# Earlier start of the TensorE row gather: reordered start-up staging, node splitting and first-super schedule across SP, PE and DVE

A Trainium2 kernel in raw Bass, reviewed for correctness before it was run.

## The reference

~~~python
import numpy as np
import jax
import jax.numpy as jnp
def _softmax(x, axis=-1):
    return jax.nn.softmax(x, axis=axis)
def _gelu(x):
    return jax.nn.gelu(x, approximate=True)
def _silu(x):
    return jax.nn.silu(x)
def _sigmoid(x):
    return jax.nn.sigmoid(x)
def _layernorm(x, axis=-1, eps=1e-05):
    m = jnp.mean(x, axis=axis, keepdims=True)
    v = jnp.var(x, axis=axis, keepdims=True)
    return (x - m) / jnp.sqrt(v + eps)
def _scatter_add(tgt, idx, src, axis=0):
    return tgt.at[idx].add(src)
def _segment_sum(src, seg, n):
    return jax.ops.segment_sum(src, seg, n)
kernel_name = 'mk_gnn_resnorm_d1_gnn_r8_71a1ea'
def setup_inputs(seed: int=0):
    np.random.seed(seed)
    _w = jnp.asarray
    def _rec_inputs():
        import jax
        import jax.numpy as jnp
        _gk = jax.random.key(seed)
        x = 0.0001712 + 1 * jax.random.normal(jax.random.fold_in(_gk, 1), (12500, 16), jnp.float32)
        src = jax.random.randint(jax.random.fold_in(_gk, 2), (400000,), 0, 12500, jnp.int32)
        dst = jnp.minimum((12500 * jax.random.uniform(jax.random.fold_in(_gk, 3), (400000,)) ** 2.0).astype(jnp.int32), 99999)
        _o = jnp.argsort(dst, stable=True)
        src = src[_o]
        dst = dst[_o]
        edge_attr_13 = 2.91757e-06 + 0.999892 * jax.random.normal(jax.random.fold_in(_gk, 12), (400000, 13), jnp.float32)
        return (x, src, dst, edge_attr_13)
    x, src, dst, edge_attr_13 = _rec_inputs()
    def _L0_gnn_setup():
        import jax, jax.numpy as jnp
        import numpy as np
        N = 6250
        E = 100000
        NC = 16
        FDIM = 13
        HID = 32
        NREPEATS = 2
        def _gru_cell(x, h, w_ih, w_hh, b_ih, b_hh):
            gi = x @ w_ih.T + b_ih
            gh = h @ w_hh.T + b_hh
            i_r, i_z, i_n = jnp.split(gi, 3, axis=1)
            h_r, h_z, h_n = jnp.split(gh, 3, axis=1)
            r = jax.nn.sigmoid(i_r + h_r)
            z = jax.nn.sigmoid(i_z + h_z)
            n = jnp.tanh(i_n + r * h_n)
            return (1.0 - z) * n + z * h
        key = jax.random.key(seed)
        ks = jax.random.split(key, 10)
        hx = jax.random.normal(ks[0], (N, NC), dtype=jnp.float32)
        edgefeats = jax.random.normal(ks[1], (E, FDIM), dtype=jnp.float32)
        edge_src = jax.random.randint(ks[2], (E,), 0, N, dtype=jnp.int32)
        edge_dst = jax.random.randint(ks[3], (E,), 0, N, dtype=jnp.int32)
        fnet_w1 = jax.random.normal(ks[4], (FDIM, HID), dtype=jnp.float32) * (1.0 / np.sqrt(FDIM))
        fnet_b1 = jnp.zeros((HID,), dtype=jnp.float32)
        fnet_w2 = jax.random.normal(ks[5], (HID, NC * NC), dtype=jnp.float32) * (0.1 / np.sqrt(HID))
        fnet_b2 = jnp.zeros((NC * NC,), dtype=jnp.float32)
        gru_w_ih = jax.random.normal(ks[6], (3 * NC, NC), dtype=jnp.float32) * (1.0 / np.sqrt(NC))
        gru_w_hh = jax.random.normal(ks[7], (3 * NC, NC), dtype=jnp.float32) * (1.0 / np.sqrt(NC))
        gru_b_ih = jnp.zeros((3 * NC,), dtype=jnp.float32)
        gru_b_hh = jnp.zeros((3 * NC,), dtype=jnp.float32)
        return {'hx': hx, 'edgefeats': edgefeats, 'edge_src': edge_src, 'edge_dst': edge_dst, 'fnet_w1': fnet_w1, 'fnet_b1': fnet_b1, 'fnet_w2': fnet_w2, 'fnet_b2': fnet_b2, 'gru_w_ih': gru_w_ih, 'gru_w_hh': gru_w_hh, 'gru_b_ih': gru_b_ih, 'gru_b_hh': gru_b_hh}
    _L0_gnn_all = _L0_gnn_setup()
    _L0_gnn_in = {k: v for k, v in _L0_gnn_all.items() if k in ('fnet_w1', 'fnet_b1', 'fnet_w2', 'fnet_b2', 'gru_w_ih', 'gru_w_hh', 'gru_b_ih', 'gru_b_hh')}
    del _L0_gnn_all
    return {'x': x, 'src': src, 'dst': dst, 'edge_attr_13': edge_attr_13, 'L0_gnn_fnet_w1': _L0_gnn_in['fnet_w1'], 'L0_gnn_fnet_b1': _L0_gnn_in['fnet_b1'], 'L0_gnn_fnet_w2': _L0_gnn_in['fnet_w2'], 'L0_gnn_fnet_b2': _L0_gnn_in['fnet_b2'], 'L0_gnn_gru_w_ih': _L0_gnn_in['gru_w_ih'], 'L0_gnn_gru_w_hh': _L0_gnn_in['gru_w_hh'], 'L0_gnn_gru_b_ih': _L0_gnn_in['gru_b_ih'], 'L0_gnn_gru_b_hh': _L0_gnn_in['gru_b_hh']}
def reference(x, src, dst, edge_attr_13, L0_gnn_fnet_w1, L0_gnn_fnet_b1, L0_gnn_fnet_w2, L0_gnn_fnet_b2, L0_gnn_gru_w_ih, L0_gnn_gru_w_hh, L0_gnn_gru_b_ih, L0_gnn_gru_b_hh):
    import jax
    import jax.numpy as jnp
    def _L0_gnn_ref(hx, edgefeats, edge_src, edge_dst, fnet_w1, fnet_b1, fnet_w2, fnet_b2, gru_w_ih, gru_w_hh, gru_b_ih, gru_b_hh):
        import jax, jax.numpy as jnp
        import numpy as np
        N = 6250
        E = 100000
        NC = 16
        FDIM = 13
        HID = 32
        NREPEATS = 2
        def _gru_cell(x, h, w_ih, w_hh, b_ih, b_hh):
            gi = x @ w_ih.T + b_ih
            gh = h @ w_hh.T + b_hh
            i_r, i_z, i_n = jnp.split(gi, 3, axis=1)
            h_r, h_z, h_n = jnp.split(gh, 3, axis=1)
            r = jax.nn.sigmoid(i_r + h_r)
            z = jax.nn.sigmoid(i_z + h_z)
            n = jnp.tanh(i_n + r * h_n)
            return (1.0 - z) * n + z * h
        n_nodes, nc = hx.shape
        w = jax.nn.relu(edgefeats @ fnet_w1 + fnet_b1) @ fnet_w2 + fnet_b2
        W = w.reshape(-1, nc, nc)
        deg = jax.ops.segment_sum(jnp.ones((edge_dst.shape[0],), hx.dtype), edge_dst, num_segments=n_nodes)
        inv_deg = 1.0 / jnp.maximum(deg, 1.0)
        for _ in range(NREPEATS):
            xj = hx[edge_src]
            m = jnp.einsum('ei,eio->eo', xj, W)
            agg = jax.ops.segment_sum(m, edge_dst, num_segments=n_nodes)
            agg = agg * inv_deg[:, None]
            hx = _gru_cell(agg, hx, gru_w_ih, gru_w_hh, gru_b_ih, gru_b_hh)
        return hx
    x = _layernorm(x + _L0_gnn_ref(x, edge_attr_13, src, dst, L0_gnn_fnet_w1, L0_gnn_fnet_b1, L0_gnn_fnet_w2, L0_gnn_fnet_b2, L0_gnn_gru_w_ih, L0_gnn_gru_w_hh, L0_gnn_gru_b_ih, L0_gnn_gru_b_hh), axis=-1)
    return x
_drawn_inputs = setup_inputs
def setup_inputs(seed=0):
    import zlib
    import numpy as np
    out = dict(_drawn_inputs(seed))
    spreads = {'L0_gnn_fnet_b1': (0.0, 2.0),
     'L0_gnn_fnet_b2': (0.0, 0.1),
     'L0_gnn_gru_b_ih': (0.0, 0.1),
     'L0_gnn_gru_b_hh': (0.0, 0.1)}
    factors = {'edge_attr_13': 3.022, 'L0_gnn_fnet_w1': 3.017}
    for name, (base, spread) in spreads.items():
        noise = np.random.default_rng([zlib.crc32(name.encode()), seed]).standard_normal(out[name].shape)
        drawn = base * np.exp(spread * noise) if base else spread * noise
        out[name] = jnp.asarray(drawn.astype(out[name].dtype))
    for name, factor in factors.items():
        out[name] = (out[name] * factor).astype(out[name].dtype)
    return out
~~~

## The kernel before

This version passed the check below.

Parts that the change does not touch are left out, as marked.

~~~python
from contextlib import ExitStack
import concourse.bass as bass
from concourse import mybir
P = 128
BANK = 512
F32 = mybir.dt.float32
I32 = mybir.dt.int32
U32 = mybir.dt.uint32
ALU = mybir.AluOpType
ACT = mybir.ActivationFunctionType
AX_X = mybir.AxisListType.X
WIN = 10
SPAN = 144
XWIN = 64
TPB = 16
BPS = 4
TPS = TPB * BPS
HT = BPS * 2
HPS = TPS // HT
TSETS = 2
TQ = TPB // TSETS
STEPS_OF = HPS // TSETS
BPR = 2
GROUPS = 8
CNT = 32
SPLIT = 3
AHEAD = 2 * BPS
CHUNK = 12
LN_EPS = 1e-5
BY_PE = ((3, 3, 3, 3, 3, 3, 3, 3), (3, 3, 3, 4, 3, 3, 3, 4))
LEAD = 4
DUO = 2
DUOS = TQ // DUO
ROW32 = 32
LOOP_PAIRS = 7
GT = [max(r[k] for r in BY_PE) for k in range(HPS)]
TG = sum(GT)
SOURCES = [max(GT[k] for k in range(m, HPS, 2)) for m in range(2)]
SLOTS = max(GT)
PICKED = 2560
PARTS = 2
LOW_BITS = 12
AR = 28
KB = 4
WHOLE = 3
TAIL = 64
CUT = 320
SIDE = 64
# ... lines 49 to 53 left out
def gnn_program(nc, x, x_t, src_tiles, src_pe_rows, src_pe_cols, dst_rows, dst_tiles, ef_t, w1_diag, w2_io, w2_oi,
                gates, gate_b, mix_w, out):
    N, C = x.shape
    NSUP = dst_rows.shape[0]
    SE = TPS * P
    EFR = ef_t.shape[1]
    HA = w2_oi.shape[0]
    HID = HA - 1
    WC = C * C
    CA = C + 1
    EDGE_TILES = 3125
    NBLK = NSUP * BPS
    NR = NBLK // BPR
    TPR = TPB * BPR
    NT = NSUP * TPS
    PAIRS = NSUP // 2
    FILL_ROWS = ROW32 - DUO * WIN
    HEAD = P * WHOLE * AR
    TAIL_FULL = (N - HEAD) // AR
    ROUNDS = 2
    NS, RP, JN = 4, 98, 4
    GW = RP * JN
    GN = NS * GW
    HALF = GW // 2
    DEG_ROWS = GROUPS * NS * 2
    RJ = NS * JN
    LAST_P = (N - (GROUPS - 1) * GN - (NS - 1) * GW) // JN
    ZW = 218
# ... lines 82 to 87 left out
    def is_real(s, at):
        return not isinstance(s, int) or s * TPS + (at % BPS) * TPB + at // BPS < EDGE_TILES
    def ring(rnd, i, par):
        whole = rnd * NSUP + par
        return whole % 2, i + (whole // 2 + 1)
    def pool_places(rnd, s, k):
        made = 0 if isinstance(s, int) and s == 0 else BY_PE[rnd][k]
        return [at for at in range(k * HT, (k + 1) * HT - made) if is_real(s, at)]
    def landed(rnd, i, par, k):
# ... lines 97 to 100 left out
        first = len(pool_places(rnd, 0, k)) - usual if par == 0 else 0
        last = len(pool_places(rnd, NSUP - 1, k)) - usual if isinstance(i, int) and i == PAIRS else 0
        return i * (16 * usual) + 16 * (earlier + usual + first + last)
    def keys_use(rnd, i, par):
# ... lines 105 to 113 left out
    table2 = nc.dram_tensor("h_rows", [GROUPS * GN, C], F32, kind="Internal").ap()
    meta_d = nc.dram_tensor("meta_d", [2, NBLK], I32, kind="Internal").ap()
    base_d = nc.dram_tensor("base_d", [NR, TPR], F32, kind="Internal").ap()
    low_d = nc.dram_tensor("low_d", [NR, BPR], F32, kind="Internal").ap()
    key_d = nc.dram_tensor("key_d", [NSUP, TG * P], I16, kind="Internal").ap()
    h_d = nc.dram_tensor("h_d", [NSUP, P, TPS * HA], F32, kind="Internal").ap()
    shift_d = nc.dram_tensor("shift_d", [TQ, NR, 2 * BPR], F32, kind="Internal").ap()
    with ExitStack() as ctx:
        def sb(name, shape, dt=F32):
            return ctx.enter_context(nc.sbuf_tensor(name, shape, dt))
        def ps(name, shape):
            return ctx.enter_context(nc.psum_tensor(name, shape, F32))
        def sem(name):
            return ctx.enter_context(nc.semaphore(name))
# ... lines 128 to 147 left out
        perm = sb("perm", [NR, TQ, 2 * BPR])
        meta_w = sb("meta_w", [NR, 2, BPR], I32)
        meta = sb("meta", [1, 2 * NBLK + NSUP], I32)
        idx = sb("idx", [P, 2, TPS], I32)
        ef = sb("ef", [EFR, 2, HPS, P])
        h_sb = sb("h_sb", [P, 2, TPS, HA])
# ... lines 154 to 158 left out
        pev = shared[:, 0:C * TPB * WIN].rearrange("p (i t n) -> p i t n", i=C, n=WIN)
        near_tmp, far_tmp = (shared[:, lo:lo + CHUNK * TPB] for lo in (PICKED + 3 * C * AR, PICKED + 3 * C * AR + CHUNK * TPB))
        picked = shared[:, PICKED:PICKED + SLOTS * C * AR].rearrange("p (m c a) -> p m c a", m=SLOTS, a=AR)
        agg_sb = sb("agg_sb", [P, TSETS, DUOS, ROW32])
# ... lines 163 to 177 left out
        keys = sb("keys", [P, 2, TG * P], I16)
        at_pe = sb("at_pe", [P, NSUP * TG], I16)
        parts = sb("parts", [P, WHOLE * PARTS + 1, AR * C], F32R)
        src_hot = [sb(f"src_hot{m}", [P, KB, SOURCES[m] * P], F32R) for m in range(2)]
        neg_key = sb("neg_key", [P, KB])
        at_hot = sb("at_hot", [P, TG, AR])
        stat_all = sb("stat_all", [P, 2, GROUPS, RJ])
        dst_nat = acc_all[:, 0:TPR * P].bitcast(I32)
        rest = acc_all[0:NR, (2 * TPR + 32) * P:(2 * TPR + 32) * P + 5 * TPR]
        lo_hi = rest[:, 0:2 * TPR].rearrange("s (k t) -> s k t", k=2)
        over, far = (rest[:, m * TPR:(m + 1) * TPR] for m in (2, 3))
        far_i = rest[:, 4 * TPR:5 * TPR].bitcast(I32)
        stat = stat_all[0:RP]
        low_b = stat_all[:].rearrange("p k q j -> p (k q j)")[:, 0:NBLK]
        base_b = mh[:]
        dst_sb = rel[:].bitcast(I32)
        counts = ef[:].rearrange("r a k e -> r (a k e)")
        deg_two = counts[0:DEG_ROWS, 0:2 * HALF].rearrange("k (m w) -> k m w", m=2)
# ... lines 196 to 208 left out
        tail_part = parts[:, PARTS * WHOLE]
        key_row, src_col, key_col = (
            acc_all[0:p, (TPR + m) * P:(TPR + m) * P + w] for p, m, w in
            ((2 * NSUP, 20, TG * P // 2), (P, 36, NSUP * TG), (P, 48, NSUP * TG)))
        whole_row = fan[:].rearrange("p k a b c -> p (k a b c)")[0:2 * NSUP, 0:TG * P // 2]
        whole_col = acc_all[:, (TPR + 20) * P:(TPR + 20) * P + NSUP * TG]
        key_out = src_row.bitcast(I16)[:, 0:TG * P // 2]
        rz_q = spare[:, 0:4 * GW].rearrange("p (k m w) -> p k m w", k=2, m=2)
# ... lines 217 to 238 left out
        I_R, I_Z, I_N, H_R, H_Z, H_N = range(6)
# ... lines 240 to 272 left out
        s_src = sem("s_src")
        s_src_col = sem("s_src_col")
        s_staged = sem("s_staged")
        s_key = sem("s_key")
        s_key_d = sem("s_key_d")
        s_keys = [sem(f"s_keys{k}") for k in range(2)]
        s_node = sem("s_node")
        s_parts = sem("s_parts")
        s_at_hot = sem("s_at_hot")
        s_src_far = sem("s_src_far")
# ... lines 283 to 339 left out
        NET_LOADS = 2 + BPS
        LANES = ((0, WIN), (WIN, WIN), (2 * WIN, WIN), (3 * WIN, ROW32 - 3 * WIN))
        LANE_LOADS = len(LANES) * DUOS - 1
        GRU_LOADS = 3
        SIDES = 3 * NS
        SIDE_FROM, SIDE_EACH = 2, 2
        FILLED_NET = 1
        FILLED_TAIL = 2
        NODE_LOADS = (5, 3)
# ... lines 349 to 371 left out
        def for_supers(eng, emit, many=1):
# ... lines 373 to 381 left out
            emit(PAIRS, 0)
        def is_first(i, par):
            return isinstance(i, int) and i == 0 and par == 0
        def is_last(i):
            return isinstance(i, int) and i == PAIRS
        def wait_pos(eng, s, value):
            if not (isinstance(value, int) and value <= 0):
                eng.wait_ge(s, value)
        @block.sync
        def _(sp):
# ... lines 392 to 406 left out
                                     .to_broadcast([many, NSUP * 2 * BPS])).then_inc(s_slot, 16)
                sp.dma_start(gate_w[:], gates).then_inc(s_gru, 16)
                sp.dma_start(bias[:], gate_b).then_inc(s_gru, 16)
                sp.dma_start(mix[:], mix_w).then_inc(s_gru, 16)
            for rnd in range(ROUNDS):
                def emit(i, par, rnd=rnd):
                    sup = 2 * i + par
                    done = rnd * NSUP + sup - 1
                    buf, _ = ring(rnd, i, par)
                    wait_pos(sp, s_super, done)
                    sp.dma_start(idx[:, buf, :], src_tiles[bass.ds(sup * P, P), :]).then_inc(s_idx[buf], 16)
                    if is_last(i) and rnd == 0:
                        sp.dma_start(h_of, x_t).then_inc(s_mh, 16)
                    if is_first(i, par) and rnd == 0:
                        sp.dma_start(src_row.bitcast(I32), src_pe_rows).then_inc(s_src, 16)
                        sp.wait_ge(s_dst_nat, 16)
                    if rnd == 0:
                        if is_first(i, par):
                            sp.dma_start(ef[:, buf], ef_t[bass.ds(sup, 1)].rearrange("a r k e -> r (a k) e")).then_inc(
                                s_ef[buf], 16)
                        if not is_last(i):
                            wait_pos(sp, s_h, sup * HPS)
                            sp.dma_start(ef[:, 1 - buf], ef_t[bass.ds(sup + 1, 1)].rearrange("a r k e -> r (a k) e")).then_inc(
                                s_ef[1 - buf], 16)
                    if is_first(i, par) and rnd == 0:
                        sp.dma_start(head_f[0],
                                     x[0:HEAD, :].rearrange("(p n) c -> p (n c)", p=P)).then_inc(s_node, 16)
                        sp.wait_ge(s_fill, FILLED_TAIL)
                        for lo in (0, TAIL):
                            sp.dma_start(tail_f[0][lo:lo + TAIL_FULL, :],
                                         x[HEAD:HEAD + TAIL_FULL * AR, :].rearrange("(p n) c -> p (n c)", n=AR)).then_inc(
                                             s_node, 16)
                            sp.dma_start(tail_f[0][lo + TAIL_FULL:lo + TAIL_FULL + 1, 0:(N - HEAD - TAIL_FULL * AR) * C],
                                         x[HEAD + TAIL_FULL * AR:N, :].rearrange("(p n) c -> p (n c)", p=1)).then_inc(
                                             s_node, 16)
                        sp.dma_start(src_col.bitcast(I32), src_pe_cols).then_inc(s_src_col, 16)
                        sp.wait_ge(s_key, 1)
                        sp.dma_start(key_d.rearrange("s (h w) -> (s h) w", h=2), key_out).then_inc(s_key_d, 16)
                        sp.wait_ge(s_key_d, 16)
                    if not is_last(i):
                        wait_pos(sp, s_src_hot, pe_total(rnd) if is_first(i, par) else pe_count(rnd, sup, 0))
                        if is_first(i, par) and rnd > 0:
                            sp.wait_ge(s_rz_sum, NS * rnd)
                        sp.dma_start(keys[:, 1 - buf, :],
                                     key_d[bass.ds(sup + 1, 1), :].to_broadcast([P, TG * P])).then_inc(
                                         s_keys[1 - buf], 16)
                    if rnd == 0 and isinstance(i, int) and i == 0 and par == 1:
                        loads_of_later()
                    if rnd == 0 and not is_first(i, par):
                        sp.wait_ge(s_relu, sup * HPS)
                        sp.dma_start(h_d[bass.ds(sup - 1, 1)].rearrange("a p w -> p (a w)"),
                                     h_sb[:, 1 - buf].rearrange("p t k -> p (t k)")).then_inc(s_h_out[1 - buf], 16)
                    if rnd == 0 and isinstance(i, int) and i == 0 and par == 1:
                        sp.wait_ge(s_staged, 1)
                        for lo, many in ((0, SIDE), (SIDE, CNT + 1)):
                            sp.dma_start(acc_all[lo:lo + many, :].rearrange("a (n w) -> a n w", w=ZW),
                                         agg_t[0:many, 1].rearrange("a b c -> a (b c)")[:, 0:ZW].unsqueeze(1)
                                         .to_broadcast([many, (N + SPAN) // ZW, ZW])).then_inc(s_acc, 16)
                    if rnd > 0:
                        if is_first(i, par):
                            sp.wait_ge(s_h_out[0], 16 * (PAIRS + 1))
                            sp.wait_ge(s_h_out[1], 16 * PAIRS)
                        sp.wait_ge(s_p, done * HPS)
                        if isinstance(i, int) and i == 0 and par == 1:
                            sp.wait_ge(s_parts, rnd + 1)
                        sp.dma_start(h_sb[:, buf].rearrange("p t k -> p (t k)"),
                                     h_d[bass.ds(sup, 1)].rearrange("a p w -> p (a w)")).then_inc(s_h_in[buf], 16)
                    if is_first(i, par) and rnd > 0:
                        sp.wait_ge(s_g, pe_total(rnd))
                        sp.wait_ge(s_table, 16 * NS * rnd)
# ... lines 477 to 504 left out
        def _(pool):
# ... lines 506 to 521 left out
            for rnd in range(ROUNDS):
# ... lines 523 to 525 left out
                def emit(i, par, rnd=rnd, rows_of=rows_of):
# ... lines 527 to 530 left out
                    for k in range(HPS):
                        if not (rnd == 0 and isinstance(i, int) and i == 0):
                            wait_pos(pool, s_p, (rnd * NSUP + sup) * HPS + (k - LEAD + 1))
                            pool.nop(nofuse=True)
# ... lines 535 to 553 left out
        def _(act):
# ... lines 555 to 580 left out
            def src_hots(rnd, i, par, s, k):
# ... lines 582 to 587 left out
                else:
                    wait_pos(act, s_g, pe_count(rnd, s, 0) - (1 - k) * (0 if isinstance(s, int) and s == 1 else BY_PE[rnd][HPS - 1]))
                for kb in range(KB):
                    act.activation(src_hot[k % 2][:, kb, 0:some * P], keys[:, buf, first * P:(first + some) * P],
# ... lines 592 to 627 left out
            for rnd in range(ROUNDS):
                def emit(i, par, rnd=rnd):
                    sup = rnd * NSUP + 2 * i + par
                    buf, _ = ring(rnd, i, par)
                    for k in range(HPS):
                        if k == 0 and not is_last(i):
                            src_hots(rnd, i + par, 1 - par, 2 * i + par + 1, 0)
                        if k == 0 and not is_first(i, par):
                            keep_agg(sup - 1)
                        if k > 0 and k + 1 < HPS and not is_last(i):
                            src_hots(rnd, i + par, 1 - par, 2 * i + par + 1, k + 1)
                        keep_products(sup, k)
                        if is_last(i) and k >= SIDE_FROM:
                            keep_sides(rnd, k)
                        if rnd == 0 and not is_last(i):
                            if k == 0:
                                wait_pos(act, s_h_out[1 - buf], 16 * (i + par))
                            relu(sup + 1, 1 - buf, k)
                        if k == 2 and not is_first(i, par):
                            keep_turned(sup - 1, 1 - buf)
                        if not is_last(i) and k == 0:
                            src_hots(rnd, i + par, 1 - par, 2 * i + par + 1, 1)
                for_supers(act, emit)
# ... lines 651 to 680 left out
        def _(pe):
            pe.wait_ge(s_net, 16 * NET_LOADS)
            def hidden(rnd, i, par, sup, k):
# ... lines 684 to 687 left out
                pe.matmul(ps_h[:, 0:HT * HA], ef[:, buf, k, :], w1_sb[:],
                          start=True, stop=True).then_inc(s_h, 1)
            def gather_rows(rnd, s, k):
                for j, (n, _, _) in enumerate(pe_tiles(rnd, k)):
                    pe.wait_ge(s_src_hot, pe_count(rnd, s, n) + 1)
                    if isinstance(s, int) and s == 1 and slot_free(rnd, k, j) < 0:
                        wait_pos(pe, s_picked, pe_total(rnd))
                    else:
# ... lines 696 to 753 left out
                        pe.wait_ge(s_gru, 16 * GRU_LOADS)
                        pe.wait_ge(s_mh, 16)
                    if m >= 3:
                        pe.wait_ge(s_side_kept, SIDES * rnd + m - 2)
                    c, g = divmod(m, 3)
                    gate(side_banks[m % 3], (H_R, H_Z, H_N)[g], h_of, c).then_inc(s_side, 1)
            for k in range(HPS):
                hidden(0, 0, 0, 0, k)
            pe.wait_ge(s_ident, 1)
            tiles_x = pe.alloc_register("tiles_x")
            pe.reg_mov(tiles_x, 0)
            sums_x = pe.alloc_register("sums_x")
            pe.reg_mov(sums_x, 0)
            for rnd in range(ROUNDS):
                if rnd > 0:
                    pe.wait_ge(s_rows, NS * rnd)
                def emit(i, par, rnd=rnd):
                    s = 2 * i + par
                    sup = rnd * NSUP + s
                    buf, _ = ring(rnd, i, par)
                    if rnd == 0:
                        pe.wait_ge(s_relu, (sup + 1) * HPS)
                    else:
                        pe.wait_ge(s_h_in[buf], 16 * (i + 1))
                    for k in range(HPS):
                        products(sup, buf, k)
                        if not is_first(i, par):
                            if k == 0:
                                pe.wait_ge(s_super, sup)
                                own_sums(rnd, sup - 1, 1 - buf, 1)
                                aggregate(sup - 1)
                            if k == 2:
                                pe.wait_ge(s_sums, TSETS * sup)
                                turn(sup - 1)
                            if k - 4 in range(visits(rnd)):
                                scatter(rnd, sup - 1, 1 - buf, k - 4)
                        if k == 6:
                            if not is_first(i, par):
                                pe.wait_ge(s_add, sup * BPS)
                            own_sums(rnd, sup, buf, 0)
                        if rnd == 0 and not is_last(i):
                            hidden(rnd, i + par, 1 - par, sup + 1, k)
                        if not is_last(i):
                            if is_first(i, par) and k == 0:
                                pe.wait_ge(s_parts, rnd + 1)
                            gather_rows(rnd, s + 1, k)
                        elif k >= SIDE_FROM:
                            side_gates(rnd, k)
                    if is_first(i, par) and rnd == 0:
                        pe.wait_ge(s_more, 1)
                    more = pe.value_load(meta[0:1, bass.ds(s + 2 * NBLK, 1)],
                                         min_val=0, max_val=N // XWIN + 1)
                    with pe.If(more > 0):
                        with pe.Fori(0, BPS) as b:
                            n_x = pe.value_load(meta[0:1, bass.ds(s * BPS + b + NBLK, 1)],
                                                min_val=0, max_val=N // XWIN + 1)
                            with pe.If(n_x > 0):
                                with pe.Fori(0, TPB):
                                    pe.reg_add(tiles_x, tiles_x, 1)
                                    pe.wait_ge(s_stage_x, tiles_x)
                                    pe.matmul(ps_x[0:HA, 0:P], h_x[:], ident[:],
                                              start=True, stop=True).then_inc(s_turn_x, 1)
                                    pe.wait_ge(s_ht_x, tiles_x)
                                    pe.matmul(ps_x[:, P:P + WC], h_xt[:], w2_sb[:],
                                              start=True, stop=True).then_inc(s_w_x, 1)
                                    with pe.Fori(0, n_x):
                                        pe.reg_add(sums_x, sums_x, 1)
                                        pe.wait_ge(s_hot_x, sums_x)
                                        pe.matmul(ps_x[0:CNT + 1, P + WC:P + WC + XWIN], msg_x[:], hot_x[:],
                                                  start=True, stop=True).then_inc(s_sum_x, 1)
                for_supers(pe, emit, LOOP_PAIRS)
# ... lines 825 to 889 left out
        def _(dve):
# ... lines 891 to 905 left out
            dve.memset(hot_sb[:], 0.0)
            def key_of(key, src, whole):
                link(dve.tensor_scalar(whole.bitcast(I32), src.bitcast(I32), 0.5, 1.0 / AR, ALU.add, ALU.mult))
                link(dve.tensor_scalar(key, whole.bitcast(I32), float(AR), None, ALU.mult))
                link(dve.tensor_tensor(whole, src.bitcast(I32), key, ALU.subtract))
                link(dve.tensor_scalar(whole, whole, 0.0, float(AR), ALU.is_lt, ALU.mult))
                link(dve.tensor_tensor(key, key, whole, ALU.subtract))
            dve.wait_ge(s_src, 16)
            key_of(key_row, src_row, whole_row)
            dve.tensor_copy(key_out, key_row).then_inc(s_key, 1)
            dve.wait_ge(s_dst_nat, 16)
            by_tile = dst_nat[0:NR, :].rearrange("s (t e) -> s t e", t=TPR)
# ... lines 918 to 925 left out
            dve.tensor_tensor(by_block(shift[:]), by_block(lo_hi[:, 0, :]), low_t,
                              ALU.subtract).then_inc(s_tab, 1)
            dve.tensor_tensor(by_block(far), by_block(lo_hi[:, 1, :]), low_t,
                              ALU.subtract).then_inc(s_tab, 1)
            dve.tensor_tensor(over, lo_hi[:, 1, :], lo_hi[:, 0, :], ALU.subtract).then_inc(s_tab, 1)
            dve.wait_ge(s_tab, 6)
            dve.tensor_scalar(low_less[:], low[:], -float(XWIN), None, ALU.add)
            link(dve.tensor_scalar(base[:], shift[:], float(XWIN), None, ALU.add))
            link(dve.scalar_tensor_tensor(out=base[:], in0=shift[:], scalar=float(SPAN - WIN) + 0.5, in1=base[:],
                                          op0=ALU.is_ge, op1=ALU.mult))
            link(dve.tensor_tensor(base[:], lo_hi[:, 0, :], base[:], ALU.subtract))
            dve.drain().then_inc(s_base, 1)
            dve.tensor_copy(perm[:].rearrange("s q (b j) -> s b j q", j=TSETS),
# ... lines 939 to 948 left out
                              ALU.logical_shift_right).then_inc(s_tab, 1)
            dve.wait_ge(s_tab, 9)
            dve.tensor_reduce(meta_w[:, 1, :], by_block(far_i), AX_X, ALU.max).then_inc(s_tab, 1)
            dve.wait_ge(s_tab, 10)
            dve.drain().then_inc(s_tab, 1)
            def split_nodes(rnd):
                dve.wait_ge(s_node, 16 * sum(NODE_LOADS[:rnd + 1]))
                def upper_of(whole):
                    upper = upper_f[rnd][:, 0:whole.shape[1]]
                    link(dve.tensor_scalar(upper.bitcast(U32), whole.bitcast(U32), LOW_BITS, LOW_BITS,
                                           ALU.logical_shift_right, ALU.logical_shift_left))
                    return upper
                for lo in range(0, WHOLE * AR * C, CUT):
                    hi = min(lo + CUT, WHOLE * AR * C)
                    whole = head_f[rnd][:, lo:hi]
                    upper = upper_of(whole)
                    dve.tensor_copy(head_part[0][:, lo:hi], upper)
                    link(dve.tensor_tensor(head_part[1][:, lo:hi], whole, upper, ALU.subtract))
                for lo in range(0, AR * C, CUT):
                    hi = min(lo + CUT, AR * C)
                    whole = tail_f[rnd][:, lo:hi]
                    upper = upper_of(whole)
                    dve.tensor_copy(tail_part[0:TAIL, lo:hi], upper[0:TAIL])
                    link(dve.tensor_tensor(tail_part[TAIL:P, lo:hi], whole[TAIL:P], upper[TAIL:P], ALU.subtract))
                dve.drain().then_inc(s_parts, 1)
            split_nodes(0)
            dve.wait_ge(s_dst, 16)
            dve.wait_ge(s_base_b, 32)
            def relative(lo, hi):
                def cut(t):
                    return t[:, lo * TPB:hi * TPB]
                def in_tiles(t):
                    return t.rearrange("p (b t) -> p b t", t=TPB)
                w = (hi - lo) * TPB
                near_of, more = near_tmp[:, 0:w], far_tmp[:, 0:w]
                link(dve.tensor_tensor(near_of, cut(dst_sb), cut(base_b), ALU.subtract))
                link(dve.tensor_tensor(in_tiles(more), in_tiles(cut(base_b)),
                                       low_b[:, lo:hi].unsqueeze(2).to_broadcast([P, hi - lo, TPB]), ALU.subtract))
                link(dve.scalar_tensor_tensor(out=more, in0=near_of, scalar=float(WIN) - 0.5, in1=more,
                                              op0=ALU.is_ge, op1=ALU.mult))
                link(dve.tensor_tensor(cut(rel).rearrange("p (s t b) -> p s b t", t=TPB, b=BPS),
                                       near_of.rearrange("p (s b t) -> p s b t", t=TPB, b=BPS),
                                       more.rearrange("p (s b t) -> p s b t", t=TPB, b=BPS), ALU.add))
            relative(0, AHEAD)
            def columns_of_tiles():
                dve.wait_ge(s_src_col, 16)
                key_of(key_col, src_col, whole_col)
                dve.tensor_tensor(at_pe[:], src_col.bitcast(I32), key_col, ALU.subtract).then_inc(s_staged, 1)
                dve.wait_ge(s_staged, 1)
            def places_of_tiles():
                dve.wait_ge(s_meta, 16)
                dve.tensor_reduce(meta[0:1, 2 * NBLK:2 * NBLK + NSUP],
                                  meta[0:1, NBLK:2 * NBLK].rearrange("a (s b) -> a s b", b=BPS), AX_X,
                                  ALU.max).then_inc(s_more, 1)
                dve.wait_ge(s_more, 1)
                dve.wait_ge(s_slot, 16 * TQ)
                dve.wait_ge(s_lane, 16 * LANE_LOADS)
                link(dve.tensor_scalar(slot_of[:], slot_of[:], lane[:, 0:1], None, ALU.add))
            dve.wait_ge(s_iota, 2)
            dve.wait_ge(s_ident, 1)
            by_duo = ident[:].rearrange("p (q w) -> p q w", w=ROW32)[:, :, 0:DUO * WIN].rearrange("p q (u n) -> p u q n", u=DUO)
            in_duo = spread_of[:].rearrange("p (u q) -> p u q", u=DUO)
            link(dve.tensor_reduce(in_duo, by_duo, AX_X, ALU.add))
            dve.tensor_reduce(mask[:], in_duo, AX_X, ALU.add)
            dve.tensor_tensor(fold[:], ident[:, 0:BPS * C], ident[:, BPS * C:2 * BPS * C], ALU.add)
            link(dve.tensor_copy(iota_ps, iota[:]))
            tiles_x = dve.alloc_register("tiles_x")
            dve.reg_mov(tiles_x, 0)
            sums_x = dve.alloc_register("sums_x")
            dve.reg_mov(sums_x, 0)
            start_x = dve.alloc_register("start_x")
            near = iota_ps[:, 0:WIN].unsqueeze(1).to_broadcast([P, 2 * HT, WIN])
            def hot_of(d):
                return hot[:, 2 * (d % 2):2 * (d % 2) + 2].rearrange("p k t n -> p (k t) n")
# ... lines 1023 to 1028 left out
            def spread(rnd, i, par, sup, k):
# ... lines 1030 to 1032 left out
                dve.wait_ge(s_xg[buf][k], landed(rnd, i, par, k))
                if not is_first(i, par):
                    dve.wait_ge(s_xg_pe, pe_count(rnd, 2 * i + par, sum(BY_PE[rnd][:k + 1])))
                dve.tensor_tensor(fan[:, k % 2],
# ... lines 1037 to 1055 left out
            def rows_hot(rnd, s):
                wait_pos(dve, s_picked, pe_count(rnd, s, 0))
                dve.tensor_tensor(at_hot[:], iota_ps[:, 0:AR].unsqueeze(1).to_broadcast([P, TG, AR]),
                                  at_pe[:, bass.ds(s * TG, TG)].unsqueeze(2).to_broadcast([P, TG, AR]),
                                  ALU.is_equal).then_inc(s_at_hot, 1)
            def pick_rows(rnd, s, k, js):
# ... lines 1062 to 1069 left out
                                          ALU.mult).then_inc(s_picked, 1)
            def keep_rows(rnd, s, buf, k):
                (n, _, at), many = pe_tiles(rnd, k)[0], BY_PE[rnd][k]
                dve.wait_ge(s_picked, pe_count(rnd, s, n) + many)
                dve.tensor_reduce(xg[:, buf, at:at + many, 0:C], picked[:, 0:many], AX_X,
                                  ALU.add).then_inc(s_xg_pe, many)
            def places(rnd, s):
                wait_pos(dve, s_sc, scattered(rnd, s, 0) - 1)
                dve.tensor_tensor(place[:], iota_ps.unsqueeze(1).to_broadcast([P, 2 * BPS, SPAN]),
                                  slot_of[:, bass.ds(s * 2 * BPS, 2 * BPS)].unsqueeze(2).to_broadcast(
                                      [P, 2 * BPS, SPAN]),
                                  ALU.is_equal).then_inc(s_place, 1)
            def add_windows(rnd, s, sup, pair):
                for b in (2 * pair, 2 * pair + 1):
                    start = dve.value_load(meta[0:1, bass.ds(s * BPS + b, 1)], min_val=0, max_val=N)
                    if b % 2 == 0:
                        dve.wait_ge(s_sc, scattered(rnd, s, b))
                    wait_pos(dve, s_add, sup * BPS + b)
                    window = acc_all[side(rnd, b), bass.ds(start, SPAN)]
                    dve.tensor_tensor(window, window, ps_window(rnd, b), ALU.add).then_inc(s_add, 1)
            for rnd in range(ROUNDS):
                if rnd > 0:
                    dve.wait_ge(s_zero, (NS + 1) * rnd)
                    link(dve.tensor_copy(iota_ps, iota[:]))
                one_hots(rnd, 0, 0)
                def emit(i, par, rnd=rnd):
                    s = 2 * i + par
                    sup = rnd * NSUP + s
                    buf, _ = ring(rnd, i, par)
                    for k in range(HPS):
                        spread(rnd, i, par, sup, k)
                        if k % 2 == 0:
                            keep_hots(k // 2)
                        elif k + 1 < HPS:
                            one_hots(rnd, s, (k + 1) // 2)
                        elif not is_last(i):
                            one_hots(rnd, s + 1, 0)
                        if k in (5, 6) and not is_first(i, par):
                            add_windows(rnd, s - 1, sup - 1, k - 5)
                        if k == 7:
                            keep_own(rnd, sup, buf, 0)
                        if k > 0:
                            if not is_last(i):
                                pick_rows(rnd, s + 1, k - 1, (0, 1))
                        elif not is_first(i, par):
                            pick_rows(rnd, s, HPS - 1, (0, 1))
                        if k == 1 and not is_first(i, par):
                            keep_own(rnd, sup - 1, 1 - buf, 1)
                        if k > 0:
                            if not is_last(i):
                                pick_rows(rnd, s + 1, k - 1, (2, 3))
                                keep_rows(rnd, s + 1, 1 - buf, k - 1)
                        elif not is_first(i, par):
                            pick_rows(rnd, s, HPS - 1, (2, 3))
                            keep_rows(rnd, s, buf, HPS - 1)
                        if is_first(i, par) and k == 0 and rnd == 0:
                            columns_of_tiles()
                        if not is_last(i) and k == 0:
                            rows_hot(rnd, s + 1)
                        if is_first(i, par) and k == 0 and rnd > 0:
                            split_nodes(rnd)
                        if rnd == 0 and isinstance(i, int) and i == 0:
                            lo = AHEAD + (par * HPS + k) * CHUNK
                            if lo < NBLK:
                                relative(lo, min(NBLK, lo + CHUNK))
                        if not is_first(i, par):
                            if k == 2:
                                places(rnd, s - 1)
                    if is_first(i, par) and rnd == 0:
                        places_of_tiles()
                        dve.wait_ge(s_acc, 32)
                    more = dve.value_load(meta[0:1, bass.ds(s + 2 * NBLK, 1)],
                                          min_val=0, max_val=N // XWIN + 1)
                    with dve.If(more > 0):
                        if rnd == 0:
                            dve.wait_ge(s_relu, (sup + 1) * HPS)
                        else:
                            dve.wait_ge(s_h_in[buf], 16 * (i + 1))
                        dve.wait_ge(s_p, (sup + 1) * HPS)
                        dve.memset(rel_x[:], 0.0)
                        dve.drain()
                        with dve.Fori(0, BPS) as b:
                            n_x = dve.value_load(meta[0:1, bass.ds(s * BPS + b + NBLK, 1)],
                                                 min_val=0, max_val=N // XWIN + 1)
                            with dve.If(n_x > 0):
                                start = dve.value_load(meta[0:1, bass.ds(s * BPS + b, 1)],
                                                       min_val=0, max_val=N)
                                with dve.Fori(0, TPB) as t:
# ... lines 1158 to 1194 left out
                if rnd == ROUNDS - 1:
# ... lines 1196 to 1198 left out
                    dve.tensor_tensor(xrows, xrows, stat[:, 0].unsqueeze(3).to_broadcast([RP, GROUPS, RJ, C]),
                                      ALU.subtract)
                last, (last_buf, _) = rnd * NSUP + NSUP - 1, ring(rnd, PAIRS, 0)
                places(rnd, NSUP - 1)
# ... lines 1203 to 1230 left out
                def new_h(c):
                    t, z, n, h = rz_q[:, c % 2, 0], rz_q[:, c % 2, 1], t_q[:, c % 2], h_of[:, c * GW:(c + 1) * GW]
                    dve.wait_ge(s_n, rnd * NS + c + 1)
                    link(dve.tensor_tensor(t, h, n, ALU.subtract))
                    link(dve.tensor_tensor(t, t, z, ALU.mult))
                    dve.tensor_tensor(h, n, t, ALU.add).then_inc(s_new, 1)
# ... lines 1237 to 1283 left out
def kernel(x, src, dst, edge_attr_13, L0_gnn_fnet_w1, L0_gnn_fnet_b1, L0_gnn_fnet_w2, L0_gnn_fnet_b2,
# ... lines 1285 to 1290 left out
    N, C = x.shape
    E, FD = edge_attr_13.shape
    HID = L0_gnn_fnet_w1.shape[1]
    HA = HID + 1
    SE = TPS * P
    NSUP = -(-E // SE)
# ... lines 1297 to 1324 left out
    arrays = {
# ... lines 1326 to 1328 left out
        "src_pe_rows": lay(src_pe.reshape(2 * NSUP, TG * P // 2)),
        "src_pe_cols": lay(src_pe.transpose(2, 0, 1).reshape(P, NSUP * TG)),
        "dst_rows": lay(dst_p.reshape(NSUP, SE)),
        "dst_tiles": lay(dst_p.reshape(-1, P).T),
# ... lines 1333 to 1337 left out
        "gate_b": lay(np.tile(np.concatenate([np.asarray(b).reshape(3, C) for b in
# ... lines 1339 to 1342 left out
    aps = {k: nc.dram_tensor("in_" + k, a.shape, mybir.dt.from_np(a.dtype), kind="ExternalInput").ap()
           for k, a in arrays.items()}
    out = nc.dram_tensor("out_0", (N, C), F32, kind="ExternalOutput").ap()
# ... lines 1346 to 1349 left out
~~~

## The change

The change lets TensorE begin gathering node rows for super 1 before the products of super 0, so that the first picked rows are ready sooner. To feed it, the per-tile column keys are loaded and computed ahead of the node split in round 0, and the round 1 split moves ahead of the super loop. The remaining `relative` chunks move from supers 0 and 1 to supers 1 and 2, which shortens the VectorE work in the first super.

~~~diff
--- before.py
+++ after.py
@@ -428,8 +428,9 @@
                             wait_pos(sp, s_h, sup * HPS)
                             sp.dma_start(ef[:, 1 - buf], ef_t[bass.ds(sup + 1, 1)].rearrange("a r k e -> r (a k) e")).then_inc(
                                 s_ef[1 - buf], 16)
                     if is_first(i, par) and rnd == 0:
+                        sp.dma_start(src_col.bitcast(I32), src_pe_cols).then_inc(s_src_col, 16)
                         sp.dma_start(head_f[0],
                                      x[0:HEAD, :].rearrange("(p n) c -> p (n c)", p=P)).then_inc(s_node, 16)
                         sp.wait_ge(s_fill, FILLED_TAIL)
                         for lo in (0, TAIL):
@@ -438,9 +439,8 @@
                                              s_node, 16)
                             sp.dma_start(tail_f[0][lo + TAIL_FULL:lo + TAIL_FULL + 1, 0:(N - HEAD - TAIL_FULL * AR) * C],
                                          x[HEAD + TAIL_FULL * AR:N, :].rearrange("(p n) c -> p (n c)", p=1)).then_inc(
                                              s_node, 16)
-                        sp.dma_start(src_col.bitcast(I32), src_pe_cols).then_inc(s_src_col, 16)
                         sp.wait_ge(s_key, 1)
                         sp.dma_start(key_d.rearrange("s (h w) -> (s h) w", h=2), key_out).then_inc(s_key_d, 16)
                         sp.wait_ge(s_key_d, 16)
                     if not is_last(i):
@@ -775,8 +775,11 @@
                         pe.wait_ge(s_relu, (sup + 1) * HPS)
                     else:
                         pe.wait_ge(s_h_in[buf], 16 * (i + 1))
                     for k in range(HPS):
+                        if is_first(i, par) and k == 0:
+                            pe.wait_ge(s_parts, rnd + 1)
+                            gather_rows(rnd, s + 1, k)
                         products(sup, buf, k)
                         if not is_first(i, par):
                             if k == 0:
                                 pe.wait_ge(s_super, sup)
@@ -793,11 +796,10 @@
                             own_sums(rnd, sup, buf, 0)
                         if rnd == 0 and not is_last(i):
                             hidden(rnd, i + par, 1 - par, sup + 1, k)
                         if not is_last(i):
-                            if is_first(i, par) and k == 0:
-                                pe.wait_ge(s_parts, rnd + 1)
-                            gather_rows(rnd, s + 1, k)
+                            if not (is_first(i, par) and k == 0):
+                                gather_rows(rnd, s + 1, k)
                         elif k >= SIDE_FROM:
                             side_gates(rnd, k)
                     if is_first(i, par) and rnd == 0:
                         pe.wait_ge(s_more, 1)
@@ -970,8 +972,15 @@
                     upper = upper_of(whole)
                     dve.tensor_copy(tail_part[0:TAIL, lo:hi], upper[0:TAIL])
                     link(dve.tensor_tensor(tail_part[TAIL:P, lo:hi], whole[TAIL:P], upper[TAIL:P], ALU.subtract))
                 dve.drain().then_inc(s_parts, 1)
+            def columns_of_tiles():
+                dve.wait_ge(s_key, 1)
+                dve.wait_ge(s_src_col, 16)
+                key_of(key_col, src_col, whole_col)
+                dve.tensor_tensor(at_pe[:], src_col.bitcast(I32), key_col, ALU.subtract).then_inc(s_staged, 1)
+                dve.wait_ge(s_staged, 1)
+            columns_of_tiles()
             split_nodes(0)
             dve.wait_ge(s_dst, 16)
             dve.wait_ge(s_base_b, 32)
             def relative(lo, hi):
@@ -989,13 +998,8 @@
                 link(dve.tensor_tensor(cut(rel).rearrange("p (s t b) -> p s b t", t=TPB, b=BPS),
                                        near_of.rearrange("p (s b t) -> p s b t", t=TPB, b=BPS),
                                        more.rearrange("p (s b t) -> p s b t", t=TPB, b=BPS), ALU.add))
             relative(0, AHEAD)
-            def columns_of_tiles():
-                dve.wait_ge(s_src_col, 16)
-                key_of(key_col, src_col, whole_col)
-                dve.tensor_tensor(at_pe[:], src_col.bitcast(I32), key_col, ALU.subtract).then_inc(s_staged, 1)
-                dve.wait_ge(s_staged, 1)
             def places_of_tiles():
                 dve.wait_ge(s_meta, 16)
                 dve.tensor_reduce(meta[0:1, 2 * NBLK:2 * NBLK + NSUP],
                                   meta[0:1, NBLK:2 * NBLK].rearrange("a (s b) -> a s b", b=BPS), AX_X,
@@ -1091,8 +1095,10 @@
                 if rnd > 0:
                     dve.wait_ge(s_zero, (NS + 1) * rnd)
                     link(dve.tensor_copy(iota_ps, iota[:]))
                 one_hots(rnd, 0, 0)
+                if rnd > 0:
+                    split_nodes(rnd)
                 def emit(i, par, rnd=rnd):
                     s = 2 * i + par
                     sup = rnd * NSUP + s
                     buf, _ = ring(rnd, i, par)
@@ -1121,16 +1127,12 @@
                                 keep_rows(rnd, s + 1, 1 - buf, k - 1)
                         elif not is_first(i, par):
                             pick_rows(rnd, s, HPS - 1, (2, 3))
                             keep_rows(rnd, s, buf, HPS - 1)
-                        if is_first(i, par) and k == 0 and rnd == 0:
-                            columns_of_tiles()
                         if not is_last(i) and k == 0:
                             rows_hot(rnd, s + 1)
-                        if is_first(i, par) and k == 0 and rnd > 0:
-                            split_nodes(rnd)
-                        if rnd == 0 and isinstance(i, int) and i == 0:
-                            lo = AHEAD + (par * HPS + k) * CHUNK
+                        if rnd == 0 and isinstance(s, int) and s in (1, 2):
+                            lo = AHEAD + ((s - 1) * HPS + k) * CHUNK
                             if lo < NBLK:
                                 relative(lo, min(NBLK, lo + CHUNK))
                         if not is_first(i, par):
                             if k == 2:
~~~

## The check

The check is the build for the chip, then a run in the instruction-level simulator with its race detector on. The run must end, and the outputs must be finite and agree with the reference within bounds. The ways it can end:

A. it passes
B. a data race: two accesses to the same memory (SBUF, PSUM or DRAM) that nothing orders, a PSUM bank conflict among them
C. a semaphore race: a wait that different increments can meet, or an increment or clear that is not ordered with a wait and can change what the wait sees
D. deadlock or hang: instructions wait on each other for ever, whether the build finds the cycle, the simulator stops, or the run times out
E. NaN or inf turns up in an output or on the way
F. wrong values: finite, but they differ from the reference by more than the check allows
G. a read of memory that was never written or still holds another tile's data, or an access out of bounds
H. the build refuses the kernel: no space, an operand or instruction that the hardware rules do not allow, or a check of the builder such as low-precision accumulation
I. the chip stops the program with an error

## The review, before the run

**Release of `acc_all` (least trusted).** `acc_all` serves as start-up scratch before it becomes the accumulator. `dst_nat` takes columns 0–4095, `key_row` 6656–8319, `src_col` 8704–9977, `key_col` 10240–11513, and `rest` starts at 12288. SP then zeroes all columns of its partitions 0–96 by DMA in super 1 of round 0. Its guard against VectorE is `sp.wait_ge(s_staged, 1)`.

Before the change, `s_staged` rose inside the first super, after `split_nodes(0)`. It therefore also showed that the node loads had landed (`dve.wait_ge(s_node, ...)`) and had been read. Now `columns_of_tiles()` raises it before `split_nodes(0)` starts and without any wait on `s_node`.

What matters is where `head_f[0]`, `tail_f[0]` and `upper_f[0]` live. Their declarations are left out, so this is inferred:
- They need 1344 + 448 + 320 = 2112 columns.
- For round 1 that is exactly one `h_sb` buffer (64·33), which explains SP's `s_parts` wait before it reloads `h_sb`.
- For round 0 the scratch map leaves 4096–6655 unnamed. 2112 columns are 16.5 tiles, and the next offset is 20. The following areas also round up to multiples of four tiles (33→36, 46→48).
- So the round 0 set very probably sits in `acc_all`.

No other visible SP wait before the zeroing depends on the split:
- `s_super` is waited at 0 and skipped.
- `s_h` ≥ 8 is met by PE's prologue, and `s_relu` ≥ 8 concerns super 0.
- `pe_count(0, 1, 0)` appears to be 0, since super 0 has no PE tiles.
- `s_key_d` concerns the key rows, not the split.

The zeroing DMA then races the `x` loads and VectorE's reads of `head_f[0]` and `tail_f[0]`. Sharing SP's queue does not order it behind the loads, because the Trainium skill's DMA page says only a completion wait orders two DMAs. The race detector should report this early in the run.

**`relative` on supers 1 and 2.** NBLK is 49·4 = 196, and (196 − 8)/12 rounds up to 16 chunks, which is exactly two supers of eight. Super 1 covers blocks 8–103 and super 2 covers 104–195. Super 2 emits its chunks only if `s` is a Python int there. If `for_supers` unrolls only pair 0 on DVE, blocks 104 and up keep raw destination integers in `rel`, and the result is wrong. The `for_supers` body and its DVE call are left out, so this stays open; a race would come first. Deadlines hold otherwise: `AHEAD` = 8 blocks serves supers 0 and 1, and chunk 0 at super 1, k = 0 precedes `one_hots` for super 2.

**Checked and found safe.**
- `whole_col` overlaps `key_row`; the new `dve.wait_ge(s_key, 1)` follows the copy that reads `key_row`.
- `src_col` does not overlap `dst_nat`, `key_row`, `whole_col` or `key_col`. Its earlier DMA overwrites nothing visible.
- `near_tmp` and `far_tmp` (3904–4287) overlap only slot 3 of `picked`. Round 0 uses three slots, so they are free.
- `at_pe` is complete before `rows_hot`, through `dve.wait_ge(s_staged, 1)`.
- PE's early gather needs three `src_hot` tiles. ACT issues `src_hots(..., 0)` before `keep_products`, so there is no cycle.
- `s_parts` counts 1 then 2, against waits of `rnd + 1`. The split does not need `products`.
- In round 1, SP's visible waits before the node loads (`s_g`, `s_table` and `s_p` among them) concern round 0 work. An earlier `split_nodes(1)` does not deadlock.
- `s_node` still receives 5 and then 3 loads, matching `NODE_LOADS`.
- Shapes, dtypes and arithmetic are unchanged.

**Chances.** A 0.19, B 0.52, C 0.02, D 0.04, E 0.01, F 0.18, G 0.02, H 0.01, I 0.01.

Forecast: B.

## The result

The version failed with a data race.

~~~text
RaceCondition: Single-core race (core 0)
WRITE(acc_all) without proper synchronization with prior op READ(acc_all) which is DVE instruction #42, but this WRITE is only synchronized with DVE instructions through #39. The current op is SDMA packets on HWDGE queue of SP (qSPDynamicHW) engines 0,1,2,3,4,5,6,7,8,9,10,11,12,13,14,15 (#45 on engine 0).
Prior Instruction I-24770 : DVE TensorTensor out=[dt.float32r@parts_set+1344:[[3136, 128], [1, 320]]] in=[dt.float32@acc_all_set+4096:[[12644, 128], [1, 320]], dt.float32@acc_all_set+5888:[[12644, 128], [1, 320]]] op=AluOpType.subtract  update:S[s_link]++1
Current Instruction I-107 :  SP DMACopy wait:S[s_staged]>=1 out=[dt.float32@acc_all_set:[[12644, 64], [218, 58], [1, 218]]] in=[dt.float32@agg_t_set+264:[[528, 64], [0, 58], [1, 218]]] queue=qSPDynamicHW mode=Copy oob_is_err=True cce_op=AluOpType.bypass single_packet=False ant_dge_precooked=False  update:S[s_acc]+=16
~~~

## The repair

A later version passed the same check. Against the failing version:

~~~diff
--- before.py
+++ after.py
@@ -452,18 +452,19 @@
                                          s_keys[1 - buf], 16)
                     if rnd == 0 and isinstance(i, int) and i == 0 and par == 1:
                         loads_of_later()
                     if rnd == 0 and not is_first(i, par):
                         sp.wait_ge(s_relu, sup * HPS)
                         sp.dma_start(h_d[bass.ds(sup - 1, 1)].rearrange("a p w -> p (a w)"),
                                      h_sb[:, 1 - buf].rearrange("p t k -> p (t k)")).then_inc(s_h_out[1 - buf], 16)
                     if rnd == 0 and isinstance(i, int) and i == 0 and par == 1:
                         sp.wait_ge(s_staged, 1)
+                        sp.wait_ge(s_parts, 1)
                         for lo, many in ((0, SIDE), (SIDE, CNT + 1)):
                             sp.dma_start(acc_all[lo:lo + many, :].rearrange("a (n w) -> a n w", w=ZW),
                                          agg_t[0:many, 1].rearrange("a b c -> a (b c)")[:, 0:ZW].unsqueeze(1)
                                          .to_broadcast([many, (N + SPAN) // ZW, ZW])).then_inc(s_acc, 16)
                     if rnd > 0:
                         if is_first(i, par):
                             sp.wait_ge(s_h_out[0], 16 * (PAIRS + 1))
                             sp.wait_ge(s_h_out[1], 16 * PAIRS)
                         sp.wait_ge(s_p, done * HPS)
~~~

## Why

**What shares the memory.** The tool's addresses confirm that the round 0 split works inside `acc_all`. The flagged read is a DVE subtract with inputs at `acc_all_set+4096` and `acc_all_set+5888`, each 128 partitions by 320 columns. Its output is at `parts_set+1344`.

That is `link(dve.tensor_tensor(head_part[1][:, lo:hi], whole, upper, ALU.subtract))` in `split_nodes(0)`. The tail loop's subtract covers only partitions `TAIL:P`, so it is ruled out. WHOLE·AR·C is 3·28·16 = 1344, so the output begins one head's width into `parts`, where `head_part[1]` would start; that fits `lo` = 0. The gap 5888 − 4096 = 1792 = 1344 + 448 fits head, tail and upper scratch laid end to end.

**Who overwrites it.** SP fills `acc_all` in super 1 of round 0. For the first 64 partitions the message shows 58 runs of 218 columns, which is 12644, the whole row. The fill therefore covers columns 4096 to 6207. Its guard is `sp.wait_ge(s_staged, 1)`, printed by the tool as `wait:S[s_staged]>=1`.

**Why the guard stopped working.** Before the change, DVE ran `split_nodes(0)` first and called `columns_of_tiles()` later, inside the first super. The `s_staged` increment came after the split in DVE order, so one wait covered both.

The change puts `columns_of_tiles()` directly before `split_nodes(0)`. The increment on the `at_pe` subtract now precedes every read of the split. SP passes its wait knowing DVE only "through #39", and the conflicting read is #42. The difference of three fits the first slice of the split: the masking `tensor_scalar`, the `tensor_copy`, then the subtract.

SP's other waits on the way do not help, these among them:
- `wait_pos(sp, s_super, done)` has `done` = 0 there and is skipped.
- `s_h` ≥ 8 is met by PE's eight prologue calls of `hidden`.
- `s_relu` ≥ 8 comes from ACT.
- `s_key_d` concerns the key rows.

**The repair.** One line is added: `sp.wait_ge(s_parts, 1)`, just before the fill. `s_parts` first rises on `dve.drain().then_inc(s_parts, 1)` at the end of `split_nodes(0)`, after its last read of the scratch. The split itself begins with `dve.wait_ge(s_node, ...)` for five loads, so the new wait also orders the fill behind the DMAs that bring `x` into that scratch.

This cures the fault, because it orders the fill after the split's last use of that scratch. It adds no cycle. SP issues the five node loads in super 0, before this wait, and the split needs nothing that SP issues after it.

The older `s_staged` wait stays. It is now implied by `s_parts`, since DVE itself waits for `s_staged` at the end of `columns_of_tiles()`, before the split. Every other line of the repair diff is context.

**What the repair settles besides.** The early gather on PE, the earlier `src_col` load, the earlier round 1 split and the move of `relative` to supers 1 and 2 are all unchanged in the version that passed. None of them was a second failure under this check.

**What stays open.** The message names the READ as the prior op, so it does not show the fill overwriting data before the split read it in this run. It also does not say why #42 is named rather than #40 or #41, which would touch the same scratch.

## On a chip

It could do harm: the engines run independently and only semaphores order them, so a fill that lands before the split has read its scratch could put wrong node values into `parts`, and the rows TensorE gathers could then be wrong with nothing in the printed code to report it. This rests on the code and on the Trainium skill's architecture overview; whether the timing on a chip would ever let the fill arrive that early is not shown, and no hardware run is printed.

## The review in hindsight

The review was right in letter and cause. The deciding step was to ask what the moved semaphore had been proving: "It therefore also showed that the node loads had landed (`dve.wait_ge(s_node, ...)`) and had been read." It then worked out that the scratch of the split fits the unnamed columns 4096–6655 of `acc_all`. The tool printed 4096 for the head and 5888 for the upper part, which agrees. It also went through other visible waits of SP before concluding that the fill races the split.

Its inference was marked as one, since the declarations are left out. Its open point about `relative` on super 2 is closed by the repaired version, which keeps that code and passes.

## What to carry to other kernels

When a change moves the instruction that raises a semaphore to an earlier place, list every wait on that semaphore and ask what each one was really relying on, including work that merely happened to come before the increment. A buffer that is scratch at start-up and something else later needs its release checked against every user of the scratch, on each engine and DMA queue, not just against whichever user used to be last. An increment on a drain at the end of a user speaks for that engine's earlier compute and for what that engine had itself waited for, so ask of each remaining user what covers it.
